# GRU weight preparation: per-bank evacuation and maximum of the fused weights, and where its steps sit in the first slots

A Trainium2 kernel in raw Bass, reviewed for correctness before it was run.

## The reference

~~~python
import numpy as np
import jax
import jax.numpy as jnp
def _softmax(x, axis=-1):
    return jax.nn.softmax(x, axis=axis)
def _gelu(x):
    return jax.nn.gelu(x, approximate=True)
def _silu(x):
    return jax.nn.silu(x)
def _sigmoid(x):
    return jax.nn.sigmoid(x)
def _layernorm(x, axis=-1, eps=1e-05):
    m = jnp.mean(x, axis=axis, keepdims=True)
    v = jnp.var(x, axis=axis, keepdims=True)
    return (x - m) / jnp.sqrt(v + eps)
def _scatter_add(tgt, idx, src, axis=0):
    return tgt.at[idx].add(src)
def _segment_sum(src, seg, n):
    return jax.ops.segment_sum(src, seg, n)
kernel_name = 'mk_adj_preln_d4_adj_r2_be734c'
def setup_inputs(seed: int=0):
    np.random.seed(seed)
    _w = jnp.asarray
    def _rec_inputs():
        import jax
        import jax.numpy as jnp
        _gk = jax.random.key(seed)
        x = -0.0005207 + 1.001 * jax.random.normal(jax.random.fold_in(_gk, 1), (64, 128, 128), jnp.float32)
        _w = (1.0 + jnp.arange(128, dtype=jnp.float32)) ** (-0.5)
        _w = _w / _w.mean()
        _pij = jnp.clip(0.015625 * _w[:, None] * _w[None, :], 0.0, 1.0)
        _a = jax.random.uniform(jax.random.fold_in(_gk, 2), (64, 128, 128)) < _pij
        _af = _a.astype(jnp.float32)
        adj = _af
        _nm = jnp.ones((64, 128), dtype=bool)
        nodemask = jnp.where(_nm, 1.0, 0.0).astype(jnp.float32)
        return (x, adj, nodemask)
    x, adj, nodemask = _rec_inputs()
    def _L0_gnn_setup():
        import jax, jax.numpy as jnp
        import numpy as np
        B, N, IN_DIM, OUT_DIM, H = (8, 512, 128, 128, 4)
        D = OUT_DIM // H
        NEG_INF = -9000000000000000.0
        LRELU_SLOPE = 0.2
        key = jax.random.key(seed)
        k1, k2, k3, k4 = jax.random.split(key, 4)
        x = jax.random.normal(k1, (B, N, IN_DIM), dtype=jnp.float32)
        adj = jax.random.randint(k2, (B, N, N), 0, 2).astype(jnp.float32)
        W = jax.random.normal(k3, (IN_DIM, H * D), dtype=jnp.float32) * jnp.sqrt(2.0 / (IN_DIM + H * D))
        a = jax.random.normal(k4, (H, 2 * D), dtype=jnp.float32) * jnp.sqrt(2.0 / (H + 2 * D))
        return {'x': x, 'adj': adj, 'W': W, 'a': a}
    _L0_gnn_all = _L0_gnn_setup()
    _L0_gnn_in = {k: v for k, v in _L0_gnn_all.items() if k in ('W', 'a')}
    del _L0_gnn_all
    def _L1_gnn_setup():
        import jax, jax.numpy as jnp
        import numpy as np
        D_IN = 128
        D_HID = 256
        key = jax.random.key(seed)
        k1, k2, k3, k4, k5, k6 = jax.random.split(key, 6)
        x = jax.random.normal(k1, (8, 2048, D_IN), dtype=jnp.float32)
        adj = jax.random.uniform(k2, (8, 2048, 2048), dtype=jnp.float32)
        s1 = 1.0 / np.sqrt(D_IN)
        s2 = 1.0 / np.sqrt(D_HID)
        W1 = jax.random.uniform(k3, (D_IN, D_HID), dtype=jnp.float32, minval=-s1, maxval=s1)
        b1 = jax.random.uniform(k4, (D_HID,), dtype=jnp.float32, minval=-s1, maxval=s1)
        W2 = jax.random.uniform(k5, (D_HID, D_IN), dtype=jnp.float32, minval=-s2, maxval=s2)
        b2 = jax.random.uniform(k6, (D_IN,), dtype=jnp.float32, minval=-s2, maxval=s2)
        eps = jnp.zeros((1,), dtype=jnp.float32)
        return {'x': x, 'adj': adj, 'eps': eps, 'W1': W1, 'b1': b1, 'W2': W2, 'b2': b2}
    _L1_gnn_all = _L1_gnn_setup()
    _L1_gnn_in = {k: v for k, v in _L1_gnn_all.items() if k in ('eps', 'W1', 'b1', 'W2', 'b2')}
    del _L1_gnn_all
    def _L2_gnn_setup():
        import jax, jax.numpy as jnp
        import numpy as np
        key = jax.random.key(seed)
        k1, k2, k3, k4 = jax.random.split(key, 4)
        B, N, F_in, F_out = (8, 1024, 128, 128)
        x = jax.random.normal(k1, (B, N, F_in), dtype=jnp.float32)
        adj = jax.random.uniform(k2, (B, N, N), dtype=jnp.float32)
        stdv = 1.0 / np.sqrt(F_out)
        weight = jax.random.uniform(k3, (F_in, F_out), dtype=jnp.float32, minval=-stdv, maxval=stdv)
        bias = jax.random.uniform(k4, (F_out,), dtype=jnp.float32, minval=-stdv, maxval=stdv)
        return {'x': x, 'adj': adj, 'weight': weight, 'bias': bias}
    _L2_gnn_all = _L2_gnn_setup()
    _L2_gnn_in = {k: v for k, v in _L2_gnn_all.items() if k in ('weight', 'bias')}
    del _L2_gnn_all
    def _L3_gnn_setup():
        import jax, jax.numpy as jnp
        import numpy as np
        B, N, D, C, L = (64, 256, 128, 128, 5)
        EDGE_P = 0.02
        def _gru_cell(m, h, w_ih, w_hh, b_ih, b_hh):
            gi = m @ w_ih.T + b_ih
            gh = h @ w_hh.T + b_hh
            i_r, i_z, i_n = jnp.split(gi, 3, axis=-1)
            h_r, h_z, h_n = jnp.split(gh, 3, axis=-1)
            r = jax.nn.sigmoid(i_r + h_r)
            z = jax.nn.sigmoid(i_z + h_z)
            n = jnp.tanh(i_n + r * h_n)
            return (1.0 - z) * n + z * h
        key = jax.random.key(seed)
        ks = jax.random.split(key, 8)
        x = jax.random.normal(ks[0], (B, N, D), dtype=jnp.float32)
        adj = (jax.random.uniform(ks[1], (B, N, N)) < EDGE_P).astype(jnp.float32)
        mask = jnp.ones((B, N), dtype=jnp.float32)
        s = 1.0 / np.sqrt(C).astype(np.float32)
        weight = jax.random.uniform(ks[2], (L, C, C), minval=-s, maxval=s, dtype=jnp.float32)
        w_ih = jax.random.uniform(ks[3], (3 * C, C), minval=-s, maxval=s, dtype=jnp.float32)
        w_hh = jax.random.uniform(ks[4], (3 * C, C), minval=-s, maxval=s, dtype=jnp.float32)
        b_ih = jax.random.uniform(ks[5], (3 * C,), minval=-s, maxval=s, dtype=jnp.float32)
        b_hh = jax.random.uniform(ks[6], (3 * C,), minval=-s, maxval=s, dtype=jnp.float32)
        return dict(x=x, adj=adj, mask=mask, weight=weight, w_ih=w_ih, w_hh=w_hh, b_ih=b_ih, b_hh=b_hh)
    _L3_gnn_all = _L3_gnn_setup()
    _L3_gnn_in = {k: v for k, v in _L3_gnn_all.items() if k in ('weight', 'w_ih', 'w_hh', 'b_ih', 'b_hh')}
    del _L3_gnn_all
    return {'x': x, 'adj': adj, 'nodemask': nodemask, 'L0_gnn_W': _L0_gnn_in['W'], 'L0_gnn_a': _L0_gnn_in['a'], 'L1_gnn_eps': _L1_gnn_in['eps'], 'L1_gnn_W1': _L1_gnn_in['W1'], 'L1_gnn_b1': _L1_gnn_in['b1'], 'L1_gnn_W2': _L1_gnn_in['W2'], 'L1_gnn_b2': _L1_gnn_in['b2'], 'L2_gnn_weight': _L2_gnn_in['weight'], 'L2_gnn_bias': _L2_gnn_in['bias'], 'L3_gnn_weight': _L3_gnn_in['weight'], 'L3_gnn_w_ih': _L3_gnn_in['w_ih'], 'L3_gnn_w_hh': _L3_gnn_in['w_hh'], 'L3_gnn_b_ih': _L3_gnn_in['b_ih'], 'L3_gnn_b_hh': _L3_gnn_in['b_hh']}
def reference(x, adj, nodemask, L0_gnn_W, L0_gnn_a, L1_gnn_eps, L1_gnn_W1, L1_gnn_b1, L1_gnn_W2, L1_gnn_b2, L2_gnn_weight, L2_gnn_bias, L3_gnn_weight, L3_gnn_w_ih, L3_gnn_w_hh, L3_gnn_b_ih, L3_gnn_b_hh):
    import jax
    import jax.numpy as jnp
    def _L0_gnn_ref(x, adj, W, a):
        import jax, jax.numpy as jnp
        import numpy as np
        B, N, IN_DIM, OUT_DIM, H = (8, 512, 128, 128, 4)
        D = OUT_DIM // H
        NEG_INF = -9000000000000000.0
        LRELU_SLOPE = 0.2
        h = jnp.einsum('bni,io->bno', x, W).reshape(x.shape[0], x.shape[1], H, D)
        h = h.transpose(0, 2, 1, 3)
        a1, a2 = (a[:, :D], a[:, D:])
        e_i = jnp.einsum('bhnd,hd->bhn', h, a1)
        e_j = jnp.einsum('bhmd,hd->bhm', h, a2)
        e = e_i[:, :, :, None] + e_j[:, :, None, :]
        e = jnp.where(e > 0, e, LRELU_SLOPE * e)
        e = jnp.where(adj[:, None, :, :] > 0, e, NEG_INF)
        attn = jax.nn.softmax(e, axis=-1)
        out = jnp.einsum('bhnm,bhmd->bhnd', attn, h)
        out = out.transpose(0, 2, 1, 3).reshape(x.shape[0], x.shape[1], H * D)
        return out
    def _L1_gnn_ref(x, adj, eps, W1, b1, W2, b2):
        import jax, jax.numpy as jnp
        import numpy as np
        D_IN = 128
        D_HID = 256
        aggregated = jnp.einsum('bnm,bmd->bnd', adj, x)
        h = (1.0 + eps) * x + aggregated
        h = jax.nn.relu(h @ W1 + b1)
        return h @ W2 + b2
    def _L2_gnn_ref(x, adj, weight, bias):
        import jax, jax.numpy as jnp
        import numpy as np
        support = jnp.einsum('bni,io->bno', x, weight)
        out = jnp.einsum('bnm,bmo->bno', adj, support)
        return out + bias
    def _L3_gnn_ref(x, adj, mask, weight, w_ih, w_hh, b_ih, b_hh):
        import jax, jax.numpy as jnp
        import numpy as np
        B, N, D, C, L = (64, 256, 128, 128, 5)
        EDGE_P = 0.02
        def _gru_cell(m, h, w_ih, w_hh, b_ih, b_hh):
            gi = m @ w_ih.T + b_ih
            gh = h @ w_hh.T + b_hh
            i_r, i_z, i_n = jnp.split(gi, 3, axis=-1)
            h_r, h_z, h_n = jnp.split(gh, 3, axis=-1)
            r = jax.nn.sigmoid(i_r + h_r)
            z = jax.nn.sigmoid(i_z + h_z)
            n = jnp.tanh(i_n + r * h_n)
            return (1.0 - z) * n + z * h
        A = (adj != 0).astype(x.dtype)
        h = x
        for l in range(weight.shape[0]):
            m = jnp.einsum('bnd,de->bne', h, weight[l])
            agg = jnp.einsum('bij,bid->bjd', A, m)
            h = _gru_cell(agg, h, w_ih, w_hh, b_ih, b_hh)
        return h * mask[..., None]
    h = jnp.maximum(_layernorm(x, axis=-1), 0.0)
    x = x + _L0_gnn_ref(h, adj, L0_gnn_W, L0_gnn_a)
    h = jnp.maximum(_layernorm(x, axis=-1), 0.0)
    x = x + _L1_gnn_ref(h, adj, L1_gnn_eps, L1_gnn_W1, L1_gnn_b1, L1_gnn_W2, L1_gnn_b2)
    h = jnp.maximum(_layernorm(x, axis=-1), 0.0)
    x = x + _L2_gnn_ref(h, adj, L2_gnn_weight, L2_gnn_bias)
    h = jnp.maximum(_layernorm(x, axis=-1), 0.0)
    x = x + _L3_gnn_ref(h, adj, nodemask, L3_gnn_weight, L3_gnn_w_ih, L3_gnn_w_hh, L3_gnn_b_ih, L3_gnn_b_hh)
    return x
_drawn_inputs = setup_inputs
def setup_inputs(seed=0):
    import zlib
    import numpy as np
    out = dict(_drawn_inputs(seed))
    spreads = {}
    factors = {'L1_gnn_b1': 3.993, 'L3_gnn_b_hh': 3.335}
    for name, (base, spread) in spreads.items():
        noise = np.random.default_rng([zlib.crc32(name.encode()), seed]).standard_normal(out[name].shape)
        drawn = base * np.exp(spread * noise) if base else spread * noise
        out[name] = jnp.asarray(drawn.astype(out[name].dtype))
    for name, factor in factors.items():
        out[name] = (out[name] * factor).astype(out[name].dtype)
    return out
~~~

## The kernel before

This version passed the check below.

Parts that the change does not touch are left out, as marked.

~~~python
from contextlib import ExitStack
import concourse.bass as bass
from concourse import mybir
from concourse.alu_op_type import AluOpType as ALU
ACT = mybir.ActivationFunctionType
AXIS = mybir.AxisListType
F32 = mybir.dt.float32
F16 = mybir.dt.float16
BF16 = mybir.dt.bfloat16
I32 = mybir.dt.int32
GRAPHS, NODES, DIM = 64, 128, 128
HEADS = 4
HEAD_DIM = DIM // HEADS
HIDDEN = 256
GRU_STEPS = 5
GATES = 3
GROUP = 4
GROUPS = GRAPHS // GROUP
COLS = GROUP * NODES
STREAMS = 4
ROUNDS = GROUPS // STREAMS
BANKS = 4
SLOTS = STREAMS * GRU_STEPS
LOOP_FROM = 2
EPS = 1e-5
SLOPE = 0.2
MASKED = -(2.0 ** 120)
LO_ROW = 32
SCALE_EXP = 12
SCORE_EXP = 7
LEAST = 2.0 ** -60
def mm(nc, out, lhsT, rhs, start=True, stop=True):
    return nc.tensor.matmul(out, lhsT, rhs, start=start, stop=stop)
def build(nc, io):
    with ExitStack() as ctx:
        def sb(name, shape, dt=F32):
            return ctx.enter_context(nc.sbuf_tensor(name, shape, dt))
        t = {}
        t["x"] = sb("x_all", [128, GRAPHS, DIM])
        t["edges"] = sb("edges", [128, GRAPHS, NODES], F16)
        t["h0T"] = sb("h0T", [128, GRAPHS, NODES])
        t["ident"] = sb("ident", [128, 128])
        t["ident16"] = sb("ident16", [128, 128], F16)
        t["identb"] = sb("identb", [128, 128], BF16)
        t["W0"] = sb("W0", [128, DIM])
        t["score_w"] = sb("score_w", [128, 128])
        t["pick_i"] = sb("pick_i", [128, HEADS, 128], F16)
        t["pick_j"] = sb("pick_j", [128, HEADS, 128], F16)
        t["self_eye"] = sb("self_eye", [128, 128])
        t["W1"] = sb("W1", [128, HIDDEN])
        t["W2"] = sb("W2", [128, 2, DIM])
        t["b1"] = sb("b1", [128, 2])
        t["b2"] = sb("b2", [128, DIM])
        t["W3"] = sb("W3", [128, DIM])
        t["b3"] = sb("b3", [128, DIM])
        t["gru_w"] = sb("gru_w", [128, 2, GRU_STEPS + 1, GATES * DIM], F16)
        t["gates_b"] = sb("gates_b", [128, 9])
        t["mask"] = sb("mask", [128, GRAPHS])
        psum = ctx.enter_context(nc.psum_tensor("psum", [128, 2, BANKS, 512], F32))
        with ExitStack() as until_gru:
            gru = GruWeights(nc, io, t, psum, until_gru)
            prologue(nc, io, t, psum, gru)
            first_layers(nc, io, t, psum, gru)
        gru_layer(nc, io, t, psum)
B_R, B_Z, B_NZ, B_IN, B_HN, UNSCALE, N_UNSCALE, SCALE, E_UNSCALE = range(9)
class Chain:
    def __init__(self, eng, signal):
        self.eng, self.signal, self.done = eng, signal, 0
    def __call__(self, ins):
        self.done += 1
        ins.then_inc(self.signal, 1)
        self.eng.wait_ge(self.signal, self.done)
def power_of_two(v, linked, largest, bits, exp, scale, unscale):
    linked(v.tensor_copy(bits[:, 0:1], largest.bitcast(I32)))
    linked(v.tensor_scalar(bits[:, 1:2], bits[:, 0:1], 0x7F800000, None, ALU.bitwise_and))
    linked(v.tensor_scalar(bits[:, 2:3], bits[:, 1:2], -1.0, float((254 + exp) << 23), ALU.mult, ALU.add))
    linked(v.tensor_scalar(bits[:, 3:4], bits[:, 1:2], float(-(exp << 23)), None, ALU.add))
    linked(v.tensor_copy(scale, bits[:, 2:3].bitcast(F32)))
    linked(v.tensor_copy(unscale, bits[:, 3:4].bitcast(F32)))
class GruWeights:
    def __init__(self, nc, io, t, psum, ctx):
        def sb(name, shape, dt=F32):
            return ctx.enter_context(nc.sbuf_tensor(name, shape, dt))
        def sem(name):
            return ctx.enter_context(nc.semaphore(name))
        self.nc, self.t = nc, t
        self.P = psum[:, :, :, :].rearrange("p s b c -> p (s b) c")
        self.gw = sb("gw", [128, GRU_STEPS, DIM])
        self.wi = sb("wi", [128, GATES, DIM])
        self.wh = sb("wh", [128, GATES, DIM])
        self.gwT = sb("gwT", [128, GRU_STEPS, DIM])
        self.wiT = sb("wiT", [128, GATES * DIM])
        self.bi = sb("bi", [128, GATES])
        self.bh = sb("bh", [128, GATES])
        self.nm = sb("nm", [64, 128])
        self.gf = sb("gf", [128, GRU_STEPS + 1, GATES * DIM])
        self.top = sb("top", [128, 1])
        self.top1 = sb("top1", [1, 2])
        self.bits = sb("bits", [128, 4], I32)
        self.ones = sb("ones", [1, 128])
        self.loaded = sem("later_weights_loaded")
        self.turned = sem("weights_transposed")
        self.kept = sem("transposes_kept")
        self.fused = sem("gru_weights_fused")
        self.fused_kept = sem("gru_weights_kept")
        self.maxed = sem("row_max_kept_gru")
        self.scale_step = sem("scale_pe_gru")
        self.link = sem("vector_link_gru")
        self.scaled = sem("gru_weights_scaled")
        self.loads = [
            (self.gw[:, :, :], io["L3_gnn_weight"].rearrange("l d e -> d l e")),
            (self.wi[:, :, :], io["L3_gnn_w_ih"].rearrange("(t c) e -> c t e", t=GATES)),
            (self.wh[:, :, :], io["L3_gnn_w_hh"].rearrange("(t c) e -> c t e", t=GATES)),
            (t["W1"][:, :], io["L1_gnn_W1"][:, :]),
            (t["W2"][:, :, :], io["L1_gnn_W2"].rearrange("(t k) d -> k t d", t=2)),
# ... lines 116 to 120 left out
        self.columns = [
            (t["b1"][:, :], io["L1_gnn_b1"].rearrange("(t p) -> p t", t=2)),
            (self.bi[:, :], io["L3_gnn_b_ih"].rearrange("(t p) -> p t", t=GATES)),
            (self.bh[:, :], io["L3_gnn_b_hh"].rearrange("(t p) -> p t", t=GATES)),
        ]
        self.all_loaded = 16 * (len(self.loads) + len(self.columns))
        self.fused_banks = [0, 1, 2, 3, 6]
        self.small_bank = 6
    def turn(self, pe):
        P, ident = self.P, self.t["ident"]
        pe.wait_ge(self.loaded, self.all_loaded)
        sources = [self.gw[:, l, :] for l in range(GRU_STEPS)] + [self.wi[:, k, :] for k in range(GATES)] + \
                  [self.wh[:, k, :] for k in range(GATES)]
        for k, src in enumerate(sources):
            self.nc.tensor.transpose(P[:, k // 4, k % 4 * 128:(k % 4 + 1) * 128], src, ident[:, :])
        self.nc.tensor.transpose(P[:, 2, 384:384 + GRAPHS], self.nm[:, :], ident[0:64, 0:64]).then_inc(self.turned, 1)
    def keep(self, dve):
        v, P = self.nc.vector, self.P
        dve.wait_ge(self.turned, 1)
        v.tensor_copy(self.gwT[:, 0:4, :], P[:, 0, :].rearrange("p (l e) -> p l e", l=4))
        v.tensor_copy(self.gwT[:, 4, :], P[:, 1, 0:128])
        v.tensor_copy(self.wiT[:, :], P[:, 1, 128:512])
        v.tensor_copy(self.gf[:, GRU_STEPS, :], P[:, 2, 0:384])
        v.tensor_copy(self.t["mask"][:, :], P[:, 2, 384:384 + GRAPHS]).then_inc(self.kept, 1)
    def fuse(self, pe):
        pe.wait_ge(self.kept, 1)
        for l, bank in enumerate(self.fused_banks):
            last = mm(self.nc, self.P[:, bank, 0:GATES * DIM], self.gwT[:, l, :], self.wiT[:, :])
        last.then_inc(self.fused, 1)
    def keep_fused(self, dve):
        v = self.nc.vector
        dve.wait_ge(self.fused, 1)
        v.tensor_copy(self.gf[:, 0:4, :], self.P[:, 0:4, 0:GATES * DIM])
        v.tensor_copy(self.gf[:, 4, :], self.P[:, self.small_bank, 0:GATES * DIM]).then_inc(self.fused_kept, 1)
        dve.wait_ge(self.fused_kept, 1)
        v.tensor_reduce(self.top[:, 0:1], self.gf[:, :, :].rearrange("p l c -> p (l c)"), AXIS.X, ALU.max,
                        apply_absolute_value=True).then_inc(self.maxed, 1)
    def turn_max(self, pe):
        pe.wait_ge(self.maxed, 1)
        self.nc.tensor.transpose(self.P[0:1, self.small_bank, 0:128], self.top[:, 0:1], self.t["ident"][:, :])\
            .then_inc(self.scale_step, 1)
    def whole_max(self, dve):
        v = self.nc.vector
        dve.wait_ge(self.scale_step, 1)
        v.tensor_reduce(self.top1[:, 1:2], self.P[0:1, self.small_bank, 0:128], AXIS.X, ALU.max).then_inc(self.maxed, 1)
        dve.wait_ge(self.maxed, 2)
        v.tensor_scalar(self.top1[:, 0:1], self.top1[:, 1:2], LEAST, None, ALU.max).then_inc(self.maxed, 1)
    def spread_max(self, pe):
        pe.wait_ge(self.maxed, 3)
        mm(self.nc, self.P[:, self.small_bank, 256:257], self.ones[:, :], self.top1[:, 0:1]).then_inc(self.scale_step, 1)
    def scale(self, dve):
        v, gb, bi, bh, gf = self.nc.vector, self.t["gates_b"], self.bi, self.bh, self.gf
        gru_w, scale = self.t["gru_w"], self.t["gates_b"][:, SCALE:SCALE + 1]
        linked = Chain(dve, self.link)
        linked(v.tensor_tensor(gb[:, B_R:B_Z + 1], bi[:, 0:2], bh[:, 0:2], ALU.add))
        linked(v.tensor_scalar(gb[:, B_NZ:B_NZ + 1], gb[:, B_Z:B_Z + 1], -1.0, None, ALU.mult))
        linked(v.tensor_copy(gb[:, B_IN:B_IN + 1], bi[:, 2:3]))
        dve.wait_ge(self.scale_step, 2)
        power_of_two(v, linked, self.P[:, self.small_bank, 256:257], self.bits, SCALE_EXP, scale,
                     gb[:, UNSCALE:UNSCALE + 1])
        linked(v.tensor_scalar(gb[:, N_UNSCALE:N_UNSCALE + 1], gb[:, UNSCALE:UNSCALE + 1], -1.0, None, ALU.mult))
        linked(v.tensor_scalar(gb[:, B_HN:B_HN + 1], bh[:, 2:3], scale, None, ALU.mult))
        dve.sem_inc(self.scaled, 1)
    def split(self, dve):
        v, gf, gru_w = self.nc.vector, self.gf, self.t["gru_w"]
        scale = self.t["gates_b"][:, SCALE:SCALE + 1]
        v.tensor_scalar(gru_w[:, 0, :, :], gf[:, :, :], scale, None, ALU.mult).then_inc(self.scaled, 1)
        dve.wait_ge(self.scaled, 2)
        v.scalar_tensor_tensor(gru_w[:, 1, :, :], gf[:, :, :], scale, gru_w[:, 0, :, :], ALU.mult, ALU.subtract)
def prologue(nc, io, t, psum, gru):
    with ExitStack() as ctx:
        def sb(name, shape, dt=F32):
            return ctx.enter_context(nc.sbuf_tensor(name, shape, dt))
        def sem(name):
            return ctx.enter_context(nc.semaphore(name))
        a1 = sb("a1", [128, DIM])
        a2 = sb("a2", [128, DIM])
        wa = sb("wa", [128, 2, DIM])
        was = sb("was", [128, 2, HEADS])
        eps = sb("eps", [128, 1])
        top = sb("top_score", [128, 1])
        top1 = sb("top1_score", [1, 2])
        bits = sb("bits_score", [128, 4], I32)
# ... lines 204 to 210 left out
        P = psum[:, :, :, :].rearrange("p s b c -> p (s b) c")
# ... lines 212 to 219 left out
        def _(sp):
            for out, in_ in loads:
                sp.dma_start(out, in_).then_inc(loaded, 16)
            for out, in_ in gru.loads:
                sp.dma_start(out, in_).then_inc(gru.loaded, 16)
            with nc.allow_non_contiguous_dma(reason="bias vectors of 256 or 384 numbers, one per partition"):
                for out, in_ in gru.columns:
                    sp.dma_start(out, in_).then_inc(gru.loaded, 16)
        @block.gpsimd
        def _(pool):
            pool.memset(ones[:, :], 1.0).then_inc(made, 1)
            for k, eye in enumerate((t["ident"], t["ident16"], t["identb"])):
                pool.memset(eye[:, :], 0.0).then_inc(glink, 1)
                pool.wait_ge(glink, k + 1)
# ... lines 234 to 245 left out
        @block.tensor
        def _(pe):
            pe.wait_ge(made, 2)
            pe.wait_ge(maxed, 1)
            nc.tensor.transpose(P[0:1, 0, 0:128], top[:, 0:1], t["ident"][:, :]).then_inc(scale_step, 1)
            pe.wait_ge(maxed, 2)
            mm(nc, P[:, 1, 0:1], ones[:, :], top1[:, 0:1]).then_inc(scale_step, 1)
        @block.vector
        def _(dve):
            linked = Chain(dve, link)
            v = nc.vector
            v.memset(t["score_w"][:, :], 0.0)
            dve.wait_ge(loaded, 16 * len(loads))
            linked(v.tensor_tensor(wa[:, 0, :], t["W0"][:, :], a1[:, :], ALU.mult))
            linked(v.tensor_tensor(wa[:, 1, :], t["W0"][:, :], a2[:, :], ALU.mult))
            linked(v.tensor_reduce(was[:, :, :], wa[:, :, :].rearrange("p k (h d) -> p k h d", h=HEADS), AXIS.X, ALU.add))
            v.tensor_reduce(top[:, 0:1], was[:, :, :].rearrange("p k h -> p (k h)"), AXIS.X, ALU.max,
                            apply_absolute_value=True).then_inc(maxed, 1)
            linked(v.tensor_scalar(eps[:, :], eps[:, :], 1.0, None, ALU.add))
            dve.wait_ge(made, 2)
            linked(v.tensor_scalar(t["self_eye"][:, :], t["ident"][:, :], eps[:, 0:1], None, ALU.mult))
            dve.wait_ge(scale_step, 1)
            linked(v.tensor_reduce(top1[:, 1:2], P[0:1, 0, 0:128], AXIS.X, ALU.max))
            v.tensor_scalar(top1[:, 0:1], top1[:, 1:2], LEAST, None, ALU.max).then_inc(maxed, 1)
            dve.wait_ge(scale_step, 2)
            power_of_two(v, linked, P[:, 1, 0:1], bits, SCORE_EXP, top[:, 0:1],
                         t["gates_b"][:, E_UNSCALE:E_UNSCALE + 1])
            for row in (0, LO_ROW):
                linked(v.tensor_scalar(t["score_w"][:, row:row + 2 * HEADS], was[:, :, :].rearrange("p k h -> p (k h)"),
                                       top[:, 0:1], None, ALU.mult))
def first_layers(nc, io, t, psum, gru):
    with ExitStack() as ctx:
        def one(name, shape, dt=F32):
            return ctx.enter_context(nc.sbuf_tensor(name, shape, dt))
        def two(name, shape, dt=F32):
            return [one(f"{name}{s}", shape, dt) for s in range(2)]
        def sem(name):
            return ctx.enter_context(nc.semaphore(name))
        LAYERS = range(4)
# ... lines 285 to 350 left out
        B_EDGE, B_TURN, B_SUM, B_HW = 4, 5, 6, 7
        P = psum[:, :, :, :].rearrange("p s b c -> p (s b) c")
        BACKS = 4
        class Group:
            def __init__(self, p, q, back):
                self.p, self.q, self.back = p, q, back
                self.number = p * 2 + (q - back)
                self.odd = (q - back) % 2
                self.count = p * 2 + (q - back + 1)
                self.loads = p * 16 + 16 * ((q - back) // 2 + 1)
                self.exists = not isinstance(p, int) or 0 <= self.number < GROUPS
                self.all = bass.ds(self.number * GROUP, GROUP)
            def graph(self, g):
                return self.number * GROUP + g
            def graph_count(self, g):
                return self.number * GROUP + (g + 1)
            def half_count(self, g):
                return self.number * 2 + (g // 2 + 1)
            def before(self, n):
                return Group(self.p, self.q, self.back + n)
        def xs(group):
            return t["x"][:, group.all, :]
        def flat(x):
            return x.rearrange("p g n -> p (g n)")
        def slots(eng, slot, between=None):
            def one_slot(p, q):
                def at(back):
                    group = Group(p, q, back)
                    return group if group.exists else None
                slot(at)
            for p in range(LOOP_FROM):
                for q in range(2):
                    if between:
                        between(p * 2 + q)
                    one_slot(p, q)
            with eng.Fori(LOOP_FROM, GROUPS // 2) as p:
                for q in range(2):
                    one_slot(p, q)
            for q in range(BACKS - 1):
                one_slot(GROUPS // 2, q)
        def wait_users(eng, *users):
            for signal, group in users:
                if group.exists:
                    eng.wait_ge(signal, group.count)
                    return
        def apart(eng, name):
            def wait_apart(signal, count):
                eng.wait_ge(signal, count)
                eng.sem_inc(passed[name], 1)
            return wait_apart
        block = ctx.enter_context(nc.Block())
        @block.sync
# ... lines 403 to 419 left out
        def _(pool):
# ... lines 421 to 428 left out
            def bias(group, n, b):
                wait_apart(y_ready[n + 1], group.count)
                pool.tensor_tensor(xs(group), xs(group), b[:, :].unsqueeze(1).to_broadcast([128, GROUP, DIM]), ALU.add)\
                    .then_inc(biased[n], 1)
            def less_max(group, g):
                pool.wait_ge(max_done, group.graph_count(g))
                pool.tensor_tensor(prob[:, g, :, :], prob[:, g, :, :],
                                   top[:, g, :].unsqueeze(2).to_broadcast([128, HEADS, NODES]),
                                   ALU.subtract).then_inc(shifted, 1)
            def normalise(group, n):
                wait_apart(var_ready[n], group.count)
                if n == 0 and group.before(1).exists:
                    wait_apart(yT_psum, group.before(1).count)
                pool.tensor_tensor(y[n][:, :, :], xs(group), mean_var[n][:, :, 0:1].to_broadcast([128, GROUP, DIM]),
                                   ALU.subtract).then_inc(centred[n // 3], 1)
                pool.wait_ge(rstd_ready[n], group.count)
                pool.wait_ge(centred[n // 3], group.count)
                pool.tensor_tensor(y[n][:, :, :], y[n][:, :, :],
                                   rstd[n][:, :].unsqueeze(2).to_broadcast([128, GROUP, DIM]), ALU.mult)\
                    .then_inc(y_ready[n], 1)
            def slot(at):
                if at(2):
                    add_self(at(2))
                if at(3):
                    bias(at(3), 1, t["b3"])
                if at(0):
                    normalise(at(0), 0)
                if at(1):
                    less_max(at(1), 0)
                    less_max(at(1), 1)
# ... lines 459 to 468 left out
            pool.wait_ge(constants, 3)
            pool.wait_ge(gru.loaded, gru.all_loaded)
            slots(pool, slot)
        @block.tensor
        def _(pe):
            def turn(bank, src):
                for g in range(GROUP):
                    last = nc.tensor.transpose(P[:, bank, g * 128:(g + 1) * 128], src[:, g, :], t["ident"][:, :])
                return last
            def turn_y0(group):
                pe.wait_ge(y_ready[0], group.count)
                wait_users(pe, (h0T_kept, group.before(4)), (x_added[0], group.before(3)), (hT_ready, group.before(1)))
                turn(B_TURN, y[0]).then_inc(yT_psum, 1)
            def score_terms(group):
                pe.wait_ge(hT_ready, group.count)
                wait_users(pe, (x_added[1], group.before(3)), (e_lo, group.before(1)))
                mm(nc, P[:, B_EDGE, :], t["score_w"][:, :], hT[:, :]).then_inc(e_psum, 1)
            def project(group):
                pe.wait_ge(hT_ready, group.count)
# ... lines 488 to 491 left out
            def turn_adj(group):
                pe.wait_ge(adj_loaded[group.odd], group.loads)
                wait_users(pe, (hW_ready, group))
                turn(B_HW, adj[group.odd]).then_inc(adjT_psum, 1)
            def scores(group, g):
                pe.wait_ge(gone_ready, group.count)
# ... lines 498 to 513 left out
            def attend(group, g):
# ... lines 515 to 519 left out
                if g == GROUP - 1:
                    last.then_inc(att_psum, 1)
            def neighbours(group, n, bank, near, signal):
                pe.wait_ge(y_ready[n + 1], group.count)
                pe.wait_ge(signal, group.count)
                if n == 1:
                    wait_users(pe, (e_lo, group.before(-2)), (x_added[1], group.before(1)))
                else:
                    wait_users(pe, (hid_ready[1], group.before(1)))
                for g in range(GROUP):
                    last = mm(nc, P[:, bank, g * 128:(g + 1) * 128], y[n + 1][:, g, :], near[:, g, :])
                last.then_inc(z_psum[n], 1)
            def hidden(group, k, bank):
                pe.wait_ge(z_ready[0], group.count)
                if k == 0:
                    wait_users(pe, (hT_ready, group.before(-2)), (h0T_kept, group.before(2)))
                mm(nc, P[:, bank, :], t["W1"][:, k * 128:(k + 1) * 128], flat(zT[0][:, :, :]))\
                    .then_inc(hid_psum[k], 1)
            def out_0(group):
                pe.wait_ge(hid_ready[0], group.count)
                pe.wait_ge(hid_ready[1], group.count)
                for g in range(GROUP):
                    for k in range(2):
                        last = mm(nc, P[:, B_TURN, g * 128:(g + 1) * 128], hid[:, k, g * 128:(g + 1) * 128],
                                  t["W2"][:, k, :], k == 0, k == 1)
                last.then_inc(out_psum[0], 1)
            def out_1(group):
                pe.wait_ge(z_ready[1], group.count)
                for g in range(GROUP):
                    last = mm(nc, P[:, B_EDGE, g * 128:(g + 1) * 128], zT[1][:, g, :], t["W3"][:, :])
                last.then_inc(out_psum[1], 1)
            def turn_y3(group):
                pe.wait_ge(y_ready[3], group.count)
                wait_users(pe, (x_added[0], group.before(-1)), (h0T_kept, group.before(1)))
                turn(B_TURN, y[3]).then_inc(h0T_psum, 1)
            def slot(at):
                if at(1):
                    project(at(1))
                if at(3):
                    neighbours(at(3), 1, B_EDGE, adjT[at(3).odd], adjT_ready)
                if at(1):
                    scores(at(1), 0)
                    scores(at(1), 1)
                if at(3):
                    out_1(at(3))
                if at(1):
                    scores(at(1), 2)
                    scores(at(1), 3)
                    turn_adj(at(1))
                if at(0):
                    turn_y0(at(0))
                if at(2):
                    neighbours(at(2), 0, B_SUM, adjT1[at(2).odd], adjT1_ready)
                if at(0):
                    score_terms(at(0))
                if at(2):
                    hidden(at(2), 1, B_SUM)
                    hidden(at(2), 0, B_TURN)
                if at(1):
                    turn_prob(at(1), 0)
                    turn_prob(at(1), 1)
                if at(2):
                    out_0(at(2))
                if at(1):
                    attend(at(1), 0)
                    turn_prob(at(1), 2)
                    turn_prob(at(1), 3)
                    attend(at(1), 1)
                    attend(at(1), 2)
                    attend(at(1), 3)
                if at(3):
                    turn_y3(at(3))
            def between(n):
                if n == 0:
                    gru.turn(pe)
                    gru.fuse(pe)
                elif n == 1:
                    pe.wait_ge(gru.fused_kept, 1)
                    gru.turn_max(pe)
                    gru.spread_max(pe)
                elif n == 2:
                    pe.wait_ge(gru.scaled, 1)
            pe.wait_ge(constants, 3)
            slots(pe, slot, between)
        @block.scalar
        def _(act):
            a = nc.scalar
            wait_apart = apart(act, "scalar")
            def rstd_of(group, n):
                act.wait_ge(var_ready[n], group.count)
                a.activation(log_var[n][:, :], mean_var[n][:, :, 1], ACT.Ln, bias=eps_col[:, 0:1]).then_inc(log_done[n], 1)
                act.wait_ge(log_done[n], group.count)
                a.activation(rstd[n][:, :], log_var[n][:, :], ACT.Exp, scale=-0.5).then_inc(rstd_ready[n], 1)
            def normalise(group, n):
                wait_apart(shift_ready[n], group.count)
                for g in range(GROUP):
                    last = a.activation(y[n][:, g, :], t["x"][:, group.graph(g), :], ACT.Relu,
                                        bias=shift[n][:, g:g + 1], scale=rstd[n][:, g:g + 1])
                last.then_inc(y_ready[n], 1)
            def keep_hT(group):
# ... lines 620 to 640 left out
            def slope(group, g):
                act.wait_ge(score_ready, group.graph_count(g))
                a.activation(prob[:, g, :, :].rearrange("p h m -> p (h m)"), P[:, g, :], ACT.Copy, scale=SLOPE)\
                    .then_inc(sloped, 1)
            def exponential(group, g):
                act.wait_ge(shifted, group.graph_count(g))
                a.activation(prob[:, g, :, :], prob[:, g, :, :], ACT.Exp, scale=t["gates_b"][:, E_UNSCALE:E_UNSCALE + 1])\
                    .then_inc(exp_done, 1)
            def keep_probT(group, g):
                act.wait_ge(probT_psum, group.graph_count(g))
                a.copy(probT[:, g, :, :].rearrange("p h n -> p (h n)"), P[:, g, :]).then_inc(probT_act, 1)
            def keep_z(group, n, bank):
                act.wait_ge(z_psum[n], group.count)
                a.copy(flat(zT[n][:, :, :]), P[:, bank, :]).then_inc(z_ready[n], 1)
            def keep_hidden(group, k, bank):
                act.wait_ge(hid_psum[k], group.count)
                a.activation(hid[:, k, :], P[:, bank, :], ACT.Relu, bias=t["b1"][:, k:k + 1]).then_inc(hid_ready[k], 1)
            def slot(at):
                if at(1):
                    keep_hW(at(1))
                if at(0):
                    rstd_of(at(0), 0)
                if at(3):
                    keep_z(at(3), 1, B_EDGE)
                if at(1):
                    slope(at(1), 0)
                if at(2):
# ... lines 668 to 705 left out
            act.wait_ge(constants, 3)
            act.wait_ge(gru.loaded, gru.all_loaded)
            slots(act, slot)
        @block.vector
        def _(dve):
            v = nc.vector
            wait_apart = apart(dve, "vector")
            def moments(group, n, signal, count):
                wait_apart(signal, count)
                for g in range(GROUP):
                    last = v.bn_stats(stats[n][:, g, :], t["x"][:, group.graph(g), :])
# ... lines 717 to 741 left out
            def leaky(group, g):
                row = prob[:, g, :, :].rearrange("p h m -> p (h m)")
                dve.wait_ge(sloped, group.graph_count(g))
                v.tensor_tensor(row, P[:, g, :], row, ALU.max).then_inc(lrelu_done, 1)
            def row_max(group, g):
                dve.wait_ge(lrelu_done, group.graph_count(g))
                v.tensor_reduce(top[:, g, :], prob[:, g, :, :], AXIS.X, ALU.max).then_inc(max_done, 1)
            def keep_probT(group, g):
                dve.wait_ge(probT_psum, group.graph_count(g))
# ... lines 751 to 759 left out
            def add_attended(group):
                dve.wait_ge(att_done, group.count)
                v.tensor_tensor(xs(group), xs(group), att[:, :, :, :].rearrange("p g h d -> p g (h d)"), ALU.add)\
                    .then_inc(x_attended, 1)
            def add_out(group, n, bank):
                dve.wait_ge(out_psum[n], group.count)
                dve.wait_ge(biased[n], group.count)
                v.tensor_tensor(xs(group), P[:, bank, :].rearrange("p (g d) -> p g d", g=GROUP), xs(group), ALU.add)\
                    .then_inc(x_added[n], 1)
            def slot(at):
                if at(3):
                    moments(at(3), 2, x_added[0], at(3).count)
                if at(2):
                    keep_probT(at(2), 3)
                if at(3):
                    shift_of(at(3), 2)
                if at(0):
                    moments(at(0), 0, x_loaded[at(0).odd], at(0).loads)
                if at(2):
# ... lines 779 to 793 left out
                    row_max(at(1), 1)
                    leaky(at(1), 2)
                    row_max(at(1), 2)
                    leaky(at(1), 3)
                if at(3):
                    moments(at(3), 3, x_added[1], at(3).count)
                if at(1):
                    row_max(at(1), 3)
                    find_edges(at(1))
                if at(0):
                    keep_e_lo(at(0))
                if at(1):
                    keep_probT(at(1), 1)
                if at(2):
                    add_out(at(2), 0, B_TURN)
            def between(n):
                if n == 0:
                    gru.keep(dve)
                elif n == 1:
                    gru.keep_fused(dve)
                    gru.whole_max(dve)
                elif n == 2:
                    gru.scale(dve)
                elif n == 3:
                    gru.split(dve)
            slots(dve, slot, between)
def gru_layer(nc, io, t, psum):
    with ExitStack() as ctx:
        def each(name, shape, dt=F32):
            return [ctx.enter_context(nc.sbuf_tensor(f"{name}{s}", shape, dt)) for s in range(STREAMS)]
        def sem(name):
            return ctx.enter_context(nc.semaphore(name))
        hp = each("h_parts", [128, 2, COLS], F16)
        hn = each("h_nodes", [128, 2, GROUP, DIM], F16)
        tp = each("t_parts", [128, 2, COLS], F16)
        r = each("r", [128, COLS])
# ... lines 830 to 834 left out
        final = each("final", [128, GROUP, NODES])
        out = each("out", [128, GROUP, DIM])
        hi_ready = sem("hi_ready")
        lo_ready = sem("lo_ready")
# ... lines 839 to 861 left out
        R, Z, N, T = range(BANKS)
# ... lines 863 to 865 left out
        class Slot:
            def __init__(self, p, i, s, back):
                self.now = (p, i, s)
                self.count = p * SLOTS + i * STREAMS + (s - back + 1)
# ... lines 870 to 880 left out
        def group(p, s):
            return bass.ds(p * (STREAMS * GROUP) + s * GROUP, GROUP)
        def state(slot):
            return t["h0T"][:, group(slot.p, slot.s), :]
        def by_graph(x):
            return x.rearrange("p (g n) -> p g n", g=GROUP)
        def slots(eng, slot):
            def one_slot(p, i, s, ended):
                def at(back):
                    found = Slot(p, i, s, back)
                    return found if found.exists else None
                slot(at, s, ended)
            def one_step(p, i, ended=None):
                for s in range(STREAMS):
                    one_slot(p, i, s, ended)
# ... lines 896 to 906 left out
        def _(pe):
# ... lines 908 to 931 left out
            def back(p, s, two_before):
# ... lines 933 to 940 left out
                last.then_inc(back_psum, 1)
            def slot(at, s, ended):
                two_before = at(2)
                if at(0):
                    turn_parts(at(0), two_before)
                if at(1):
                    pe.wait_ge(t_lo, at(1).count)
                    gate(at(1).bank[R], 0, at(1).step, tp[at(1).s], stop=True).then_inc(r_psum, 1)
                    gate(at(1).bank[T], 2, at(1).step, tp[at(1).s], start=True, stop=True).then_inc(n_psum, 1)
                if ended is not None:
                    back(ended, s, two_before)
# ... lines 952 to 956 left out
                if at(1):
                    gate(at(1).bank[Z], 1, at(1).step, tp[at(1).s], stop=True).then_inc(z_psum, 1)
                if at(0):
                    if two_before:
                        pe.wait_ge(r_ready, two_before.count)
                    gate(at(0).bank[R], 0, GRU_STEPS, hp[s], start=True)
                    if ended is not None:
                        pe.wait_ge(out_ready, group_count(ended, s))
                    gate(at(0).bank[N], 2, GRU_STEPS, hp[s], start=True, stop=True).then_inc(h_share, 1)
            slots(pe, slot)
        @block.scalar
        def _(act):
            a = nc.scalar
            def keep_final(p, s):
                act.wait_ge(h_ready, p * SLOTS + (SLOTS + s + 1))
                a.copy(final[s][:, :, :], t["h0T"][:, group(p, s), :]).then_inc(final_kept, 1)
            def slot(at, s, ended):
                if ended is not None and s == 0:
                    keep_final(ended, 0)
# ... lines 976 to 997 left out
        def _(pool):
            def slot(at, s, ended):
                if at(0):
                    now = at(0)
# ... lines 1002 to 1013 left out
        def _(dve):
            v = nc.vector
            def finish(p, s):
# ... lines 1017 to 1023 left out
                last.then_inc(out_ready, 1)
            def slot(at, s, ended):
                if at(0):
                    dve.wait_ge(h_ready, at(0).count)
# ... lines 1028 to 1071 left out
NAMES = ["x", "adj", "nodemask", "L0_gnn_W", "L0_gnn_a", "L1_gnn_eps", "L1_gnn_W1", "L1_gnn_b1", "L1_gnn_W2",
         "L1_gnn_b2", "L2_gnn_weight", "L2_gnn_bias", "L3_gnn_weight", "L3_gnn_w_ih", "L3_gnn_w_hh", "L3_gnn_b_ih",
         "L3_gnn_b_hh"]
def kernel(**inputs):
# ... lines 1076 to 1080 left out
    for name in NAMES:
        a = np.ascontiguousarray(inputs[name])
        arrays[f"in_{name}"] = a
        io[name] = nc.dram_tensor(f"in_{name}", a.shape, mybir.dt.from_np(a.dtype), kind="ExternalInput").ap()
    io["out"] = nc.dram_tensor("out_x", (GRAPHS, NODES, DIM), F32, kind="ExternalOutput").ap()
# ... lines 1086 to 1089 left out
~~~

## The change

The change shortens the scaling of the fused GRU weights at the start of the pipeline. Each fused product signals on its own, so the Vector engine can copy a bank and take its absolute maximum straight from PSUM while TensorE fills the next one. A last small reduction joins the six partial maxima. The `between` hook is replaced by a slot number passed to `slot`, so the steps can sit inside slot 0, and the `Chain` class becomes a closure.

~~~diff
--- before.py
+++ after.py
@@ -62,15 +62,15 @@
             prologue(nc, io, t, psum, gru)
             first_layers(nc, io, t, psum, gru)
         gru_layer(nc, io, t, psum)
 B_R, B_Z, B_NZ, B_IN, B_HN, UNSCALE, N_UNSCALE, SCALE, E_UNSCALE = range(9)
-class Chain:
-    def __init__(self, eng, signal):
-        self.eng, self.signal, self.done = eng, signal, 0
-    def __call__(self, ins):
-        self.done += 1
-        ins.then_inc(self.signal, 1)
-        self.eng.wait_ge(self.signal, self.done)
+def chain(eng, link):
+    done = [0]
+    def linked(ins):
+        done[0] += 1
+        ins.then_inc(link, 1)
+        eng.wait_ge(link, done[0])
+    return linked
 def power_of_two(v, linked, largest, bits, exp, scale, unscale):
     linked(v.tensor_copy(bits[:, 0:1], largest.bitcast(I32)))
     linked(v.tensor_scalar(bits[:, 1:2], bits[:, 0:1], 0x7F800000, None, ALU.bitwise_and))
     linked(v.tensor_scalar(bits[:, 2:3], bits[:, 1:2], -1.0, float((254 + exp) << 23), ALU.mult, ALU.add))
@@ -93,8 +93,9 @@
         self.bi = sb("bi", [128, GATES])
         self.bh = sb("bh", [128, GATES])
         self.nm = sb("nm", [64, 128])
         self.gf = sb("gf", [128, GRU_STEPS + 1, GATES * DIM])
+        self.tops = sb("tops", [128, GRU_STEPS + 1])
         self.top = sb("top", [128, 1])
         self.top1 = sb("top1", [1, 2])
         self.bits = sb("bits", [128, 4], I32)
         self.ones = sb("ones", [1, 128])
@@ -144,35 +145,37 @@
         v.tensor_copy(self.t["mask"][:, :], P[:, 2, 384:384 + GRAPHS]).then_inc(self.kept, 1)
     def fuse(self, pe):
         pe.wait_ge(self.kept, 1)
         for l, bank in enumerate(self.fused_banks):
-            last = mm(self.nc, self.P[:, bank, 0:GATES * DIM], self.gwT[:, l, :], self.wiT[:, :])
-        last.then_inc(self.fused, 1)
+            mm(self.nc, self.P[:, bank, 0:GATES * DIM], self.gwT[:, l, :], self.wiT[:, :]).then_inc(self.fused, 1)
     def keep_fused(self, dve):
         v = self.nc.vector
-        dve.wait_ge(self.fused, 1)
-        v.tensor_copy(self.gf[:, 0:4, :], self.P[:, 0:4, 0:GATES * DIM])
-        v.tensor_copy(self.gf[:, 4, :], self.P[:, self.small_bank, 0:GATES * DIM]).then_inc(self.fused_kept, 1)
-        dve.wait_ge(self.fused_kept, 1)
-        v.tensor_reduce(self.top[:, 0:1], self.gf[:, :, :].rearrange("p l c -> p (l c)"), AXIS.X, ALU.max,
+        for l, bank in enumerate(self.fused_banks):
+            dve.wait_ge(self.fused, l + 1)
+            v.tensor_copy(self.gf[:, l, :], self.P[:, bank, 0:GATES * DIM]).then_inc(self.fused_kept, 1)
+            v.tensor_reduce(self.tops[:, l:l + 1], self.P[:, bank, 0:GATES * DIM], AXIS.X, ALU.max,
+                            apply_absolute_value=True)
+        v.tensor_reduce(self.tops[:, GRU_STEPS:], self.gf[:, GRU_STEPS, :], AXIS.X, ALU.max,
                         apply_absolute_value=True).then_inc(self.maxed, 1)
+        dve.wait_ge(self.maxed, 1)
+        v.tensor_reduce(self.top[:, 0:1], self.tops[:, :], AXIS.X, ALU.max).then_inc(self.maxed, 1)
     def turn_max(self, pe):
-        pe.wait_ge(self.maxed, 1)
+        pe.wait_ge(self.maxed, 2)
         self.nc.tensor.transpose(self.P[0:1, self.small_bank, 0:128], self.top[:, 0:1], self.t["ident"][:, :])\
             .then_inc(self.scale_step, 1)
     def whole_max(self, dve):
         v = self.nc.vector
         dve.wait_ge(self.scale_step, 1)
         v.tensor_reduce(self.top1[:, 1:2], self.P[0:1, self.small_bank, 0:128], AXIS.X, ALU.max).then_inc(self.maxed, 1)
-        dve.wait_ge(self.maxed, 2)
+        dve.wait_ge(self.maxed, 3)
         v.tensor_scalar(self.top1[:, 0:1], self.top1[:, 1:2], LEAST, None, ALU.max).then_inc(self.maxed, 1)
     def spread_max(self, pe):
-        pe.wait_ge(self.maxed, 3)
+        pe.wait_ge(self.maxed, 4)
         mm(self.nc, self.P[:, self.small_bank, 256:257], self.ones[:, :], self.top1[:, 0:1]).then_inc(self.scale_step, 1)
     def scale(self, dve):
         v, gb, bi, bh, gf = self.nc.vector, self.t["gates_b"], self.bi, self.bh, self.gf
         gru_w, scale = self.t["gru_w"], self.t["gates_b"][:, SCALE:SCALE + 1]
-        linked = Chain(dve, self.link)
+        linked = chain(dve, self.link)
         linked(v.tensor_tensor(gb[:, B_R:B_Z + 1], bi[:, 0:2], bh[:, 0:2], ALU.add))
         linked(v.tensor_scalar(gb[:, B_NZ:B_NZ + 1], gb[:, B_Z:B_Z + 1], -1.0, None, ALU.mult))
         linked(v.tensor_copy(gb[:, B_IN:B_IN + 1], bi[:, 2:3]))
         dve.wait_ge(self.scale_step, 2)
@@ -251,9 +254,9 @@
             pe.wait_ge(maxed, 2)
             mm(nc, P[:, 1, 0:1], ones[:, :], top1[:, 0:1]).then_inc(scale_step, 1)
         @block.vector
         def _(dve):
-            linked = Chain(dve, link)
+            linked = chain(dve, link)
             v = nc.vector
             v.memset(t["score_w"][:, :], 0.0)
             dve.wait_ge(loaded, 16 * len(loads))
             linked(v.tensor_tensor(wa[:, 0, :], t["W0"][:, :], a1[:, :], ALU.mult))
@@ -371,19 +374,17 @@
         def xs(group):
             return t["x"][:, group.all, :]
         def flat(x):
             return x.rearrange("p g n -> p (g n)")
-        def slots(eng, slot, between=None):
-            def one_slot(p, q):
+        def slots(eng, slot):
+            def one_slot(p, q, number=None):
                 def at(back):
                     group = Group(p, q, back)
                     return group if group.exists else None
-                slot(at)
+                slot(at, number)
             for p in range(LOOP_FROM):
                 for q in range(2):
-                    if between:
-                        between(p * 2 + q)
-                    one_slot(p, q)
+                    one_slot(p, q, p * 2 + q)
             with eng.Fori(LOOP_FROM, GROUPS // 2) as p:
                 for q in range(2):
                     one_slot(p, q)
             for q in range(BACKS - 1):
@@ -445,9 +446,9 @@
                 pool.wait_ge(centred[n // 3], group.count)
                 pool.tensor_tensor(y[n][:, :, :], y[n][:, :, :],
                                    rstd[n][:, :].unsqueeze(2).to_broadcast([128, GROUP, DIM]), ALU.mult)\
                     .then_inc(y_ready[n], 1)
-            def slot(at):
+            def slot(at, number):
                 if at(2):
                     add_self(at(2))
                 if at(3):
                     bias(at(3), 1, t["b3"])
@@ -551,9 +552,14 @@
             def turn_y3(group):
                 pe.wait_ge(y_ready[3], group.count)
                 wait_users(pe, (x_added[0], group.before(-1)), (h0T_kept, group.before(1)))
                 turn(B_TURN, y[3]).then_inc(h0T_psum, 1)
-            def slot(at):
+            def slot(at, number):
+                if number == 0:
+                    gru.turn(pe)
+                    gru.fuse(pe)
+                if number == 2:
+                    pe.wait_ge(gru.scaled, 1)
                 if at(1):
                     project(at(1))
                 if at(3):
                     neighbours(at(3), 1, B_EDGE, adjT[at(3).odd], adjT_ready)
@@ -571,8 +577,11 @@
                 if at(2):
                     neighbours(at(2), 0, B_SUM, adjT1[at(2).odd], adjT1_ready)
                 if at(0):
                     score_terms(at(0))
+                if number == 0:
+                    gru.turn_max(pe)
+                    gru.spread_max(pe)
                 if at(2):
                     hidden(at(2), 1, B_SUM)
                     hidden(at(2), 0, B_TURN)
                 if at(1):
@@ -588,20 +597,10 @@
                     attend(at(1), 2)
                     attend(at(1), 3)
                 if at(3):
                     turn_y3(at(3))
-            def between(n):
-                if n == 0:
-                    gru.turn(pe)
-                    gru.fuse(pe)
-                elif n == 1:
-                    pe.wait_ge(gru.fused_kept, 1)
-                    gru.turn_max(pe)
-                    gru.spread_max(pe)
-                elif n == 2:
-                    pe.wait_ge(gru.scaled, 1)
             pe.wait_ge(constants, 3)
-            slots(pe, slot, between)
+            slots(pe, slot)
         @block.scalar
         def _(act):
             a = nc.scalar
             wait_apart = apart(act, "scalar")
@@ -654,9 +653,9 @@
                 a.copy(flat(zT[n][:, :, :]), P[:, bank, :]).then_inc(z_ready[n], 1)
             def keep_hidden(group, k, bank):
                 act.wait_ge(hid_psum[k], group.count)
                 a.activation(hid[:, k, :], P[:, bank, :], ACT.Relu, bias=t["b1"][:, k:k + 1]).then_inc(hid_ready[k], 1)
-            def slot(at):
+            def slot(at, number):
                 if at(1):
                     keep_hW(at(1))
                 if at(0):
                     rstd_of(at(0), 0)
@@ -765,9 +764,15 @@
                 dve.wait_ge(out_psum[n], group.count)
                 dve.wait_ge(biased[n], group.count)
                 v.tensor_tensor(xs(group), P[:, bank, :].rearrange("p (g d) -> p g d", g=GROUP), xs(group), ALU.add)\
                     .then_inc(x_added[n], 1)
-            def slot(at):
+            def slot(at, number):
+                if number == 0:
+                    gru.keep(dve)
+                elif number == 2:
+                    gru.scale(dve)
+                elif number == 3:
+                    gru.split(dve)
                 if at(3):
                     moments(at(3), 2, x_added[0], at(3).count)
                 if at(2):
                     keep_probT(at(2), 3)
@@ -799,25 +804,19 @@
                     moments(at(3), 3, x_added[1], at(3).count)
                 if at(1):
                     row_max(at(1), 3)
                     find_edges(at(1))
+                if number == 0:
+                    gru.keep_fused(dve)
                 if at(0):
                     keep_e_lo(at(0))
+                if number == 0:
+                    gru.whole_max(dve)
                 if at(1):
                     keep_probT(at(1), 1)
                 if at(2):
                     add_out(at(2), 0, B_TURN)
-            def between(n):
-                if n == 0:
-                    gru.keep(dve)
-                elif n == 1:
-                    gru.keep_fused(dve)
-                    gru.whole_max(dve)
-                elif n == 2:
-                    gru.scale(dve)
-                elif n == 3:
-                    gru.split(dve)
-            slots(dve, slot, between)
+            slots(dve, slot)
 def gru_layer(nc, io, t, psum):
     with ExitStack() as ctx:
         def each(name, shape, dt=F32):
             return [ctx.enter_context(nc.sbuf_tensor(f"{name}{s}", shape, dt)) for s in range(STREAMS)]
~~~

## The check

The check is the build for the chip, then a run in the instruction-level simulator with its race detector on. The run must end, and the outputs must be finite and agree with the reference within bounds. The ways it can end:

A. it passes
B. a data race: two accesses to the same memory (SBUF, PSUM or DRAM) that nothing orders, a PSUM bank conflict among them
C. a semaphore race: a wait that different increments can meet, or an increment or clear that is not ordered with a wait and can change what the wait sees
D. deadlock or hang: instructions wait on each other for ever, whether the build finds the cycle, the simulator stops, or the run times out
E. NaN or inf turns up in an output or on the way
F. wrong values: finite, but they differ from the reference by more than the check allows
G. a read of memory that was never written or still holds another tile's data, or an access out of bounds
H. the build refuses the kernel: no space, an operand or instruction that the hardware rules do not allow, or a check of the builder such as low-precision accumulation
I. the chip stops the program with an error

## The review, before the run

The riskiest part is PSUM reuse around the fused weights, since the wait `pe.wait_ge(gru.fused_kept, 1)` is gone.

**Banks 0 to 3 and 6.**
- `fuse` writes them after `pe.wait_ge(self.kept, 1)`. That wait covers every read in `keep`, because `kept` rides on the last copy there.
- `keep_fused` reads bank l after `dve.wait_ge(self.fused, l + 1)`. `fused` has one incrementer and five increments, and matmuls finish in order.
- TensorE may write the next bank while Vector reads this one. The banks differ, so there is no conflict.
- TensorE's next write to bank 6 is `turn_max`, after `pe.wait_ge(self.maxed, 2)`. The second `maxed` increment is on the reduction into `top`, issued after all ten PSUM reads. The wait therefore replaces the dropped one and is stronger.
- Banks 0 to 3 are next written in slot 1, after `spread_max` has waited for `maxed` 4.
- In slot 0, `turn_y0` and `score_terms` use banks 5 and 4, which the fused weights never use. Vector reading 0 to 3 and 6 beside them is safe.

**`maxed` and `scale_step`.**
- The reduce of `gf[:, GRU_STEPS, :]` gives `maxed` 1 and `top` gives 2. `whole_max` gives 3, waits for 3, then gives 4.
- TensorE waits for 2 and 4. All increments come from Vector in program order, so no wait can be met by the wrong one.
- `scale_step` reaches 1 in `turn_max` and 2 in `spread_max`. Vector waits for 1 in `whole_max` and 2 in `scale`.
- `fused_kept` now has no waiter, which is harmless.

**Same-engine reads on Vector.**
- `tops[:, 0:5]` is written without its own signals. `dve.wait_ge(self.maxed, 1)` sits on the sixth, later reduction before `tops` is read. This is the "last one signals" pattern that `keep` and the old `keep_fused` already used.
- `gf[:, GRU_STEPS, :]` comes from `keep`. The route `kept`, then `fuse`, then `fused` orders it before its reduction.
- `gf[:, 0:5, :]` is read by `split` in slot 3, long after the `maxed` waits.

**Deadlock.**
- TensorE's order is unchanged: turn, fuse, `turn_y0(0)`, `score_terms(0)`, `turn_max`, `spread_max`, slot 1. Everything between the new call site and slot 1 is guarded by `at(1)`, `at(2)` or `at(3)`, none of which exists in slot 0.
- On Vector, only `keep_fused` moves ahead of `keep_e_lo(at(0))`, and it needs nothing but `fuse`.
- `whole_max` stays after `keep_e_lo`, which the old order also required before TensorE could reach slot 1. No new cycle appears.

**Bank 6 until `scale`.** Column 256 must survive slot 1. The TensorE work between `spread_max` and `pe.wait_ge(gru.scaled, 1)` is the same as before, and the earlier version passed.

**Slot numbering.** `p * 2 + q` gives 0 to 3 for `LOOP_FROM = 2`. Trips of `Fori` and the tail pass None, so each GRU step is emitted once. The order `scale` in slot 2, `split` in slot 3 is kept.

**Values and shapes.**
- The copied fp32 values equal the PSUM values, and the maximum of maxima equals the old single maximum. The final reduction needs no absolute value, since its inputs are already non-negative.
- Each reduction of a fused bank reads the 384 columns that the matmul wrote, so nothing unwritten is touched there. Outputs are `[128, 1]`.
- VectorE may read PSUM, with one PSUM input per instruction.
- `tops` costs 24 bytes per partition.

**`chain`.** The closure counts, signals and waits exactly as the class did. Both visible users are converted.

The place deserving least trust is the sync block, whose body is not shown. If it passed a one-argument `slot` to `slots`, the build would stop with a Python error. All four visible callers were converted, and a leftover use of `Chain` in hidden lines is equally unlikely.

Chances: A 92%, B 2%, C 1%, D 1%, E 0.5%, F 1%, G 0.5%, H 2%, I 0%.

Forecast: A

## The result

The version passed the check.

## Why

The version passed. The explanation is a reading of the printed lines; no variant with a part left out was run.

**Banks of the fused products.** `fuse` writes banks 0, 1, 2, 3 and 6, and each matmul now carries `.then_inc(self.fused, 1)`. `keep_fused` waits `dve.wait_ge(self.fused, l + 1)` before the copy and the reduction of the bank that holds product l. TensorE can be writing the next bank at that time, but never the bank being read. Had the single increment on the last matmul been kept, the second wait, for 2, could never be met and Vector would hang (not run).

**Bank 6 after the dropped wait.** `pe.wait_ge(gru.fused_kept, 1)` stood before `turn_max` and kept it off bank 6 until it had been copied. The old wait for `maxed` 1 already implied the same, since Vector issued that reduction after its own wait for `fused_kept`. Now `pe.wait_ge(self.maxed, 2)` alone does so. The second `maxed` increment belongs to the reduction into `top`, which Vector issues after every PSUM read in `keep_fused`. `score_terms`, which comes before `turn_max` in TensorE's order, writes bank 4, and `turn_y0` writes bank 5.

**The numbers on `maxed`.** There are four increments, all from Vector:
- the sixth partial maximum gives 1;
- `top` gives 2;
- `top1[:, 1:2]` gives 3;
- `top1[:, 0:1]` gives 4.

The waits are 1 (Vector), 2 (`turn_max`), 3 (`whole_max`) and 4 (`spread_max`). The inserted reduction moved every later count by one, and all three later waits moved with it. With `turn_max` left at 1, TensorE could read `top` before its first write. With `spread_max` left at 3, it could do the same to `top1[:, 0:1]` (neither run).

**`tops`.** Five of its columns are written without a signal. Vector waits for `maxed` 1, which sits on the reduction issued after them. The old `keep_fused` used the same form: an unsignalled copy into `gf[:, 0:4, :]`, a signalled copy into `gf[:, 4, :]`, then a wait. That version passed too.

**Order in slot 0.** On TensorE the new steps follow `score_terms(at(0))`; the calls after them need `at(1)`, `at(2)` or `at(3)`, which do not exist there. On Vector the order is `keep_fused`, `keep_e_lo(at(0))`, `whole_max`. `keep_fused` needs only `fuse`, which TensorE has already issued, so once Vector reaches it, TensorE's wait for 2 is met. If `spread_max` stood before `score_terms`, TensorE would wait for 4 while Vector stood in `keep_e_lo`; should that step wait on `score_terms`, as its place suggests, the two would be stuck (its body is left out; not run).

**Values.** The copies keep the fp32 products, and the maximum of six absolute maxima is the old maximum. The last reduction needs no absolute value. `GRU_STEPS:` selects the one remaining column of `tops`.

**Not settled.** The body of `attend` and the sync block are left out. That column 256 of bank 6 survives slot 1 cannot be read from the printed lines; it rests on the orders of TensorE and Vector from `spread_max` to `scale` being the same as in the earlier version, and on both versions passing. Whether the change saves time is not shown.

## On a chip

The PSUM page of the Trainium skill says that two engines on one bank and quadrant at once raise an error on the chip; by the code, Vector reads the bank of each fused product only after its matmul has signalled, while the later matmuls of `fuse` write other banks, so none is expected between these writes and reads. The `tops` columns rest on a later Vector instruction's signal covering the earlier ones, and nothing shown runs that on a chip.

## The review in hindsight

The forecast was right. The deciding step was the check of what keeps `turn_max` off bank 6 once the wait is dropped: "The second `maxed` increment is on the reduction into `top`, issued after all ten PSUM reads." Counting the `maxed` increments against all four waits closed the other likely fault, a stale number after an inserted increment. The deadlock argument also placed the calls in code order on both engines before concluding.

For column 256 of bank 6 the review leaned on the earlier version having passed. That is reasonable, because neither TensorE's work between `spread_max` and the wait on `scaled` nor Vector's between `whole_max` and `scale` changed, and the lines that would show it directly are left out. The doubt about the sync block was a fair one and came to nothing.

## What to carry to other kernels

When a wait is removed, name the wait that now covers the same buffer, and check that its increment can come only after every read the old wait protected has finished. When an instruction with an increment is inserted into a chain, recount every later wait on that semaphore, on all engines. When steps move inside a slot, write out the order on each engine and check that the other engine can reach everything a wait needs without itself waiting, directly or through a third engine, on something behind that wait.
